# First chunk's normalised input: transposed on the TensorEngine through PSUM instead of by DMA, with the transpose counts and prologue load order adjusted to match

A Trainium2 kernel in raw Bass, reviewed for correctness before it was run.

## The reference

~~~python
import numpy as np
import jax
import jax.numpy as jnp
def _softmax(x, axis=-1):
    return jax.nn.softmax(x, axis=axis)
def _gelu(x):
    return jax.nn.gelu(x, approximate=True)
def _silu(x):
    return jax.nn.silu(x)
def _sigmoid(x):
    return jax.nn.sigmoid(x)
def _layernorm(x, axis=-1, eps=1e-05):
    m = jnp.mean(x, axis=axis, keepdims=True)
    v = jnp.var(x, axis=axis, keepdims=True)
    return (x - m) / jnp.sqrt(v + eps)
def _scatter_add(tgt, idx, src, axis=0):
    return tgt.at[idx].add(src)
def _segment_sum(src, seg, n):
    return jax.ops.segment_sum(src, seg, n)
kernel_name = 'mk_flamingo_gated_d1_seqx_r2_7b05c7'
def setup_inputs(seed: int=0):
    np.random.seed(seed)
    _w = jnp.asarray
    def _rec_inputs():
        import jax
        import jax.numpy as jnp
        _rk = jax.random.key(seed)
        x = 7.22e-05 + 1 * jax.random.normal(jax.random.fold_in(_rk, 1), (4, 2048, 512), jnp.float32)
        _lenS = 2048 - jax.random.randint(jax.random.fold_in(_rk, 7), (4,), 0, max(1, 2048 // 4) + 1, jnp.int32)
        _lenS2 = 154 - jax.random.randint(jax.random.fold_in(_rk, 8), (4,), 0, max(1, 154 // 4) + 1, jnp.int32)
        _ctx_1024P = jax.random.normal(jax.random.fold_in(_rk, 11), (4, 16, 512), jnp.float32)
        _ctx_1024c = jax.random.dirichlet(jax.random.fold_in(_rk, 511), 0.3 * jnp.ones((16,), jnp.float32), (4, 154))
        _ctx_1024t = jnp.einsum('bsk,bkd->bsd', _ctx_1024c, _ctx_1024P)
        _ctx_1024t = _ctx_1024t * jax.lax.rsqrt(jnp.mean(jnp.square(_ctx_1024t)) + 1e-12) * 0.953939
        ctx_1024 = 4.14335e-05 + 0.999786 * (_ctx_1024t + 0.3 * jax.random.normal(jax.random.fold_in(_rk, 611), (4, 154, 512), jnp.float32))
        _g = jax.random.normal(jax.random.fold_in(_rk, 9001), (2, 1), jnp.float32)
        _g = jnp.sign(_g) * jnp.maximum(jnp.abs(_g), 1.0) + (_g == 0) * 1.0
        g_xattn = _g[0]
        g_ffn = _g[1]
        return (x, ctx_1024, g_xattn, g_ffn)
    x, ctx_1024, g_xattn, g_ffn = _rec_inputs()
    def _L0_xattn_setup():
        import jax, jax.numpy as jnp
        import numpy as np
        N_EMBD = 512
        N_HEAD = 16
        key = jax.random.key(seed)
        ks = jax.random.split(key, 8)
        C = N_EMBD
        s = 1.0 / np.sqrt(C)
        return {'x': jax.random.normal(ks[0], (8, 512, C), jnp.float32), 'encoder_output': jax.random.normal(ks[1], (8, 288, C), jnp.float32), 'Wq': jax.random.normal(ks[2], (C, C), jnp.float32) * s, 'bq': jnp.zeros((C,), jnp.float32), 'Wkv': jax.random.normal(ks[3], (2 * C, C), jnp.float32) * s, 'bkv': jnp.zeros((2 * C,), jnp.float32), 'Wo': jax.random.normal(ks[4], (C, C), jnp.float32) * s, 'bo': jnp.zeros((C,), jnp.float32)}
    _L0_xattn_all = _L0_xattn_setup()
    _L0_xattn_in = {k: v for k, v in _L0_xattn_all.items() if k in ('Wq', 'bq', 'Wkv', 'bkv', 'Wo', 'bo')}
    del _L0_xattn_all
    def _L0_ffn_setup():
        import jax, jax.numpy as jnp
        import numpy as np
        EXP_W, MAN_W = (4, 3)
        EXP_MAC, MAN_MAC = (5, 10)
        B, S, D = (8, 1024, 512)
        H = 4 * D
        def float_quantize(x, exp, man):
            bias = 2 ** (exp - 1) - 1
            min_exp = 1 - bias
            max_val = (2.0 - 2.0 ** (-man)) * 2.0 ** bias
            ax = jnp.abs(x)
            e = jnp.floor(jnp.log2(jnp.where(ax > 0, ax, 1.0)))
            e = jnp.maximum(e, float(min_exp))
            scale = jnp.exp2(e - man)
            q = jnp.round(x / scale) * scale
            q = jnp.where(jnp.abs(q) > max_val, jnp.sign(x) * jnp.inf, q)
            return jnp.where(ax == 0, x, q)
        key = jax.random.key(seed)
        k = jax.random.split(key, 5)
        return {'x': jax.random.normal(k[0], (B, S, D), dtype=jnp.float32), 'w1': jax.random.normal(k[1], (H, D), dtype=jnp.float32) * 0.02, 'b1': jax.random.normal(k[2], (H,), dtype=jnp.float32) * 0.02, 'w2': jax.random.normal(k[3], (D, H), dtype=jnp.float32) * 0.02, 'b2': jax.random.normal(k[4], (D,), dtype=jnp.float32) * 0.02}
    _L0_ffn_all = _L0_ffn_setup()
    _L0_ffn_in = {k: v for k, v in _L0_ffn_all.items() if k in ('w1', 'b1', 'w2', 'b2')}
    del _L0_ffn_all
    return {'x': x, 'ctx_1024': ctx_1024, 'g_xattn': g_xattn, 'g_ffn': g_ffn, 'L0_xattn_Wq': _L0_xattn_in['Wq'], 'L0_xattn_bq': _L0_xattn_in['bq'], 'L0_xattn_Wkv': _L0_xattn_in['Wkv'], 'L0_xattn_bkv': _L0_xattn_in['bkv'], 'L0_xattn_Wo': _L0_xattn_in['Wo'], 'L0_xattn_bo': _L0_xattn_in['bo'], 'L0_ffn_w1': _L0_ffn_in['w1'], 'L0_ffn_b1': _L0_ffn_in['b1'], 'L0_ffn_w2': _L0_ffn_in['w2'], 'L0_ffn_b2': _L0_ffn_in['b2']}
def reference(x, ctx_1024, g_xattn, g_ffn, L0_xattn_Wq, L0_xattn_bq, L0_xattn_Wkv, L0_xattn_bkv, L0_xattn_Wo, L0_xattn_bo, L0_ffn_w1, L0_ffn_b1, L0_ffn_w2, L0_ffn_b2):
    import jax
    import jax.numpy as jnp
    def _L0_xattn_ref(x, encoder_output, Wq, bq, Wkv, bkv, Wo, bo):
        import jax, jax.numpy as jnp
        import numpy as np
        N_EMBD = 512
        N_HEAD = 16
        B, T, C = x.shape
        I = encoder_output.shape[1]
        H, D = (N_HEAD, C // N_HEAD)
        q = jnp.einsum('btc,oc->bto', x, Wq) + bq
        kv = jnp.einsum('bic,oc->bio', encoder_output, Wkv) + bkv
        k, v = (kv[..., :C], kv[..., C:])
        q = q.reshape(B, T, H, D).transpose(0, 2, 1, 3)
        k = k.reshape(B, I, H, D).transpose(0, 2, 1, 3)
        v = v.reshape(B, I, H, D).transpose(0, 2, 1, 3)
        att = jnp.einsum('bhtd,bhid->bhti', q, k) * (1.0 / np.sqrt(D))
        att = jax.nn.softmax(att, axis=-1)
        y = jnp.einsum('bhti,bhid->bhtd', att, v)
        y = y.transpose(0, 2, 1, 3).reshape(B, T, C)
        return jnp.einsum('btc,oc->bto', y, Wo) + bo
    def _L0_ffn_ref(x, w1, b1, w2, b2):
        import jax, jax.numpy as jnp
        import numpy as np
        EXP_W, MAN_W = (4, 3)
        EXP_MAC, MAN_MAC = (5, 10)
        B, S, D = (8, 1024, 512)
        H = 4 * D
        def float_quantize(x, exp, man):
            bias = 2 ** (exp - 1) - 1
            min_exp = 1 - bias
            max_val = (2.0 - 2.0 ** (-man)) * 2.0 ** bias
            ax = jnp.abs(x)
            e = jnp.floor(jnp.log2(jnp.where(ax > 0, ax, 1.0)))
            e = jnp.maximum(e, float(min_exp))
            scale = jnp.exp2(e - man)
            q = jnp.round(x / scale) * scale
            q = jnp.where(jnp.abs(q) > max_val, jnp.sign(x) * jnp.inf, q)
            return jnp.where(ax == 0, x, q)
        h = jax.nn.relu(jnp.einsum('bsd,hd->bsh', x, w1) + b1)
        hq = float_quantize(h, EXP_W, MAN_W)
        wq = float_quantize(w2, EXP_W, MAN_W)
        bq = float_quantize(b2, EXP_MAC, MAN_MAC)
        out = jnp.einsum('bsh,dh->bsd', hq, wq) + bq
        out = float_quantize(out, EXP_MAC, MAN_MAC)
        return out
    x = x + jnp.tanh(g_xattn[0]) * _L0_xattn_ref(_layernorm(x, axis=-1), ctx_1024, L0_xattn_Wq, L0_xattn_bq, L0_xattn_Wkv, L0_xattn_bkv, L0_xattn_Wo, L0_xattn_bo)
    x = x + jnp.tanh(g_ffn[0]) * _L0_ffn_ref(_layernorm(x, axis=-1), L0_ffn_w1, L0_ffn_b1, L0_ffn_w2, L0_ffn_b2)
    return x
_drawn_inputs = setup_inputs
def setup_inputs(seed=0):
    import zlib
    import numpy as np
    out = dict(_drawn_inputs(seed))
    spreads = {'L0_xattn_bq': (0.0, 0.498), 'L0_xattn_bkv': (0.0, 0.1), 'L0_xattn_bo': (0.0, 0.1)}
    factors = {'L0_ffn_b1': 4.458, 'L0_ffn_b2': 3.458}
    for name, (base, spread) in spreads.items():
        noise = np.random.default_rng([zlib.crc32(name.encode()), seed]).standard_normal(out[name].shape)
        drawn = base * np.exp(spread * noise) if base else spread * noise
        out[name] = jnp.asarray(drawn.astype(out[name].dtype))
    for name, factor in factors.items():
        out[name] = (out[name] * factor).astype(out[name].dtype)
    return out
~~~

## The kernel before

This version passed the check below.

Parts that the change does not touch are left out, as marked.

~~~python
from contextlib import ExitStack
import concourse.bass as bass
from concourse import mybir
F32 = mybir.dt.float32
F16 = mybir.dt.float16
F8 = mybir.dt.float8e4
U32 = mybir.dt.uint32
ALU = mybir.AluOpType
ACT = mybir.ActivationFunctionType
AX = mybir.AxisListType
ABSMAX = bass.bass_isa.ReduceOp.absmax
P = 128
C = 512
KT = C // P
NH, DH = 16, 32
GH = P // DH
HID = 2048
HT = HID // P
TILES = 4
CHUNK = TILES * P
SLOTS = 16
DMA = 16
XLOAD_AT = [-16, -15, -14, -13]
LN1_STAT_AT = [-15, -14, -13, -12]
LN1_APPLY_AT = [-14, -13, -12, -11]
XT_AT = [-13, -12, -11, -10]
Q_AT = [-8, -7, -5, -4]
QSTACK_AT = [-3, 3]
SCORE_AT = list(range(0, 16))
EXP_AT = list(range(1, 17))
VALUE_AT = list(range(2, 18))
RELOAD_AT = [5, 5, 6, 7]
RESID_AT = [6, 7, 9, 11]
YT_AT = [6, 10, 14, 18]
OUT_AT = [7, 11, 15, 19]
LN2_APPLY_AT = [8, 12, 16, 20]
X2T_AT = [9, 13, 17, 21]
FFN_PLACES = [2 * s + half for s in range(23, 23 + SLOTS) for half in range(2 if s % 4 == 3 else 1)]
HIDDEN_AT, FFN_AT = FFN_PLACES[:HT], FFN_PLACES[HT:]
STACK = 3
PASSES = ((0, 0), (0, 1), (1, 0))
XS = 256.0
LN_EPS = 1e-5
TINY = 1e-30
PROB_LOG = 8.317766166719343
def build(nc, x, ctx_t, g_xattn, g_ffn, wq_t, bq, wk_t, bk, wv_t, bv, wo_t, bo, w1_t, b1, w2_t, b2, out):
    NB, NK = ctx_t.shape[2], ctx_t.shape[3]
    NCH = x.shape[0] // CHUNK
    CPB = NCH // NB
    KR = GH * NK
    NJ = -(-KR // P)
# ... lines 52 to 54 left out
    VW = DH + 1
    GV = GH * VW
    HK = 2 * NK
    TW = P * NJ
    x_dram = x.rearrange("(n p) d -> n p d", p=P)
    out_dram = out.rearrange("(n p) d -> n p d", p=P)
    with ExitStack() as es:
        def sb(name, shape, dt):
            return es.enter_context(nc.sbuf_tensor(name, shape, dt))
        def sem(name):
            return es.enter_context(nc.semaphore(name))
# ... lines 66 to 113 left out
        WKV = 2 * KT * C
        CTX = KT * NB * NK
# ... lines 116 to 120 left out
        VST = 2 * 2 * GH * GV
# ... lines 122 to 127 left out
        def bank(name):
            return es.enter_context(nc.psum_tensor(name, [P, 512], F32))
        s_ps = es.enter_context(nc.psum_tensor("s_ps", [P, 2, 512], F32))
        t_ps = es.enter_context(nc.psum_tensor("t_ps", [P, 2, 512], F32))
        y_ps = bank("y_ps")
        acc = y_ps[:, 0:2 * GV].rearrange("p (a h d) -> p a h d", a=2, h=GH)
        f_ps = bank("f_ps")
        shared = [bank("shared0"), bank("shared1")]
        turned_view = t_ps[:].rearrange("p a n -> p (a n)")[:, 0:TW]
        score_view = s_ps[:, :, 0:HK].rearrange("p a (h k) -> p a h k", h=2)
        x_in = [sem(f"x_in{t}") for t in range(TILES)]
        resid_in = [sem(f"resid_in{t}") for t in range(TILES)]
        stored = [sem(f"stored{t}") for t in range(TILES)]
        q_in = [sem("q_in0"), sem("q_in1")]
        ln1_stats, ln1_rs, ln1_done = sem("ln1_stats"), sem("ln1_rs"), sem("ln1_done")
        ln2_stats, ln2_rs, ln2_done = sem("ln2_stats"), sem("ln2_rs"), sem("ln2_done")
        shared_out = sem("shared_out")
        x_hi_done, x_split = sem("x_hi_done"), sem("x_split")
        xt_in = [sem("xt_in0"), sem("xt_in1")]
        q_done, q_hi, q_lo = sem("q_done"), sem("q_hi"), sem("q_lo")
        scored, maxed, subtracted = sem("scored"), sem("maxed"), sem("subtracted")
        turned, exped, prob_lo = sem("turned"), sem("exped"), sem("prob_lo")
        valued, summed, inverted, y_done = sem("valued"), sem("summed"), sem("inverted"), sem("y_done")
        yt_turned, yt_hi = sem("yt_turned"), sem("yt_hi")
        o_done, resid_ready = sem("o_done"), sem("resid_ready")
        x2t_turned, x2t_hi = sem("x2t_turned"), sem("x2t_hi")
        hid_done, hid_moved = sem("hid_done"), sem("hid_moved")
        half_done, half_moved = sem("half_done"), sem("half_moved")
        ffn_done, ffn_moved, out_ready = sem("ffn_done"), sem("ffn_moved"), sem("out_ready")
        w_in = {n: sem("in_" + n) for n in ("bias", "bv", "small", "ctx", "wk", "wv", "wq", "wo")}
        w12_in = [sem("w12_in_a"), sem("w12_in_b"), sem("w12_in_c")]
        ident_ready, cleared, ones_set = sem("ident_ready"), sem("cleared"), sem("ones_set")
        chain = sem("chain")
        mags, amaxed = sem("mags"), sem("amaxed")
# ... lines 162 to 175 left out
        def run(stage_fn, at, i, s):
            for k, r in enumerate(at):
                if r % SLOTS == s and live(i - r // SLOTS):
                    stage_fn(i - r // SLOTS, k)
        def run_half(stage_fn, at, i, s, half):
            for k, r in enumerate(at):
                lag, place = divmod(r, 2 * SLOTS)
                if place == 2 * s + half and live(i - lag):
                    stage_fn(i - lag, k)
        def later(c, k=0):
            return not isinstance(c, int) or c * SLOTS + k > 0
        SHARED = (("q", Q_AT), ("y", YT_AT), ("o", OUT_AT), ("x2", X2T_AT))
        def shared_count(name, c, k):
            order = [n for n, _ in SHARED]
            slot, place = dict(SHARED)[name][k], order.index(name)
            ahead = [(slot - r - (order.index(other) > place)) // SLOTS for other, at in SHARED for r in at]
            if isinstance(c, int):
                return sum(min(max(c + 1 + n, 0), NCH) for n in ahead)
            return c * len(ahead) + (len(ahead) + sum(ahead))
        def shared_bank(name, c, k):
            count = shared_count(name, c if isinstance(c, int) else 4, k)
            return shared[count % 2][:]
        def last_chunk(c):
# ... lines 199 to 215 left out
        HALF = NB // 2 * NK
        KV_JOBS = ([("k", m, 0) for m in range(KT)] + [("v", 0, r) for r in range(2)]
                   + [("k", m, 1) for m in range(KT)] + [("v", b, r) for b in range(1, NB) for r in range(2)])
        K_DONE = 2 * KT + 2
        EARLY = len(KV_JOBS) - 6
# ... lines 221 to 227 left out
        WO_MAG, WO_SCALE, WO_HI, WO_LO = 1, 2, 4, 5
# ... lines 229 to 233 left out
        HALF_AT = [{j: 14 + (j + 1) // 2 for j in range(1 - half, HT, 2)} for half in range(2)]
        HALF_COLS = slice(0, CHUNK // 2)
# ... lines 236 to 264 left out
        def _(sp):
            def x_load(c, t):
                if later(c):
                    sp.wait_ge(x_split, (c - 1) * TILES + t + 1)
                sp.dma_start(xin[:, t, :], x_dram[c * TILES + t]).then_inc(x_in[t], DMA)
            def turn_x(c, t):
                wait_apart(sp, x_split, c * TILES + t + 1)
                if t == 0 and later(c):
                    wait_apart(sp, q_done, c * TILES)
                for part in range(2):
                    sp.dma_start_transpose(xT[:, part, :, t * P:t * P + P], x16[:, t % 2, part, :]
                                           ).then_inc(xt_in[t % 2], DMA)
            def q_stack(c, half):
                sp.wait_ge(q_lo, c * TILES + TILES)
                if later(c):
                    sp.wait_ge(scored, (c - 1) * SLOTS + (half + 1) * SLOTS // 2)
                else:
                    sp.wait_ge(part_lo, 2)
                cols = slice(half * CHUNK // 2, (half + 1) * CHUNK // 2)
                for g in range(GH):
                    for r in range(STACK):
                        sp.dma_start(qstack[DH * r:DH * r + DH, g:NH:GH, cols],
                                     qparts[DH * g:DH * g + DH, r // 2, :, cols]).then_inc(q_in[half], DMA)
            def reload(c, t):
                if not isinstance(c, int) or c >= 2:
                    sp.wait_ge(stored[t], (c - 1) * DMA)
                elif (c, t) == (0, 1):
                    for landed in k_in:
                        sp.wait_ge(landed, DMA * GH * STACK)
                elif (c, t) == (1, 0):
                    for landed in v_in:
                        sp.wait_ge(landed, DMA * len(pieces))
                sp.dma_start(resid[:, c % 2, t, :], x_dram[c * TILES + t]).then_inc(resid_in[t], DMA)
            def store(c, t):
                sp.wait_ge(out_ready, c * TILES + t + 1)
                sp.dma_start(out_dram[c * TILES + t], resid[:, c % 2, t, :]).then_inc(stored[t], DMA)
            def iteration(i, slots):
                for s in slots:
# ... lines 303 to 312 left out
                    if isinstance(i, int) and i == 0:
                        once(lambda t: reload(0, t), {1: 4, 2: 4, 3: 4}, i, s)
                    else:
                        run(reload, RELOAD_AT, i, s)
            def key_move(half):
                sp.wait_ge(kv_lo, KT if half == 0 else K_DONE)
                for g in range(GH):
                    for r in range(STACK):
# ... lines 321 to 324 left out
            def value_move(b):
                sp.wait_ge(kv_lo, KT + 2 if b == 0 else K_DONE + 2 * b)
                sp.wait_ge(ones_set, 1)
                for src, row, n, j, at, h, slot in pieces:
                    sp.dma_start(vals[j][at:at + n, b, :, slot, :],
                                 vst[b % 2][row:row + n, src, :, h].rearrange("p a g d -> p a (g d)")
                                 ).then_inc(v_in[b], DMA)
            def w1_load(n):
                if n == 0:
                    sp.wait_ge(part_lo, 1)
# ... lines 335 to 342 left out
            def w2_load(n):
                if n in (0, 2):
                    sp.wait_ge(w1_ready, 2 + n)
                else:
                    sp.wait_ge(w2_ready, n)
                place = W2_PLACE[n]
                sp.dma_start(stage[place], w2_t[:, 4 * n:4 * n + 4].rearrange("p k n -> p (k n)")
                             ).then_inc(w12_in[place], DMA)
            def prologue():
                for t in range(TILES):
                    x_load(0, t)
                for dst, src in ((bias_in[:, 0:4], bq), (bias_in[:, 4:8], bk)):
                    sp.dma_start(dst, src).then_inc(w_in["bias"], DMA)
                sp.dma_start(stage[2], wq_t).then_inc(w_in["wq"], DMA)
                sp.dma_start(ctx32, ctx_t.rearrange("p k b n -> p (k b n)")).then_inc(w_in["ctx"], DMA)
                sp.dma_start(stage[0], wk_t).then_inc(w_in["wk"], DMA)
                sp.dma_start(stage[1], wv_t).then_inc(w_in["wv"], DMA)
                sp.dma_start(bv32, bv.partition_broadcast(P)).then_inc(w_in["bv"], DMA)
                for dst, src in ((gates[:, 0:1], g_xattn.partition_broadcast(P)),
                                 (gates[:, 1:2], g_ffn.partition_broadcast(P)), (b1_sb[:], b1),
                                 (gbo[:], bo.partition_broadcast(P)), (y32[:, 0, :], b2.partition_broadcast(P))):
                    sp.dma_start(dst, src).then_inc(w_in["small"], DMA)
                for t in range(TILES):
                    turn_x(0, t)
                for t in range(TILES):
                    x_load(1, t)
                w1_load(0)
                sp.wait_ge(part_lo, 3)
                sp.dma_start(stage[0], wo_t).then_inc(w_in["wo"], DMA)
                q_stack(0, 0)
                w1_load(1)
                key_move(0)
                w1_load(2)
                reload(0, 0)
                value_move(0)
            prologue()
            grid(sp, iteration)
            for t in range(TILES):
                sp.wait_ge(stored[t], NCH * DMA)
        @block.tensor
        def _(pe):
            def product(dst, lhs, rhs, n_k):
# ... lines 385 to 389 left out
            def keys_values(n):
# ... lines 391 to 398 left out
                if kind == "k":
                    cols = slice(h * HALF, (h + 1) * HALF)
                    product(kv_bank(n)[:, 0:HALF], lambda a, k: wk[:, a, k, m * P:m * P + P],
                            lambda b, k: ctx[:, b, k, cols], KT).then_inc(kv_done, 1)
                else:
                    k0, q = m * NK + h * P, key_rows[h]
                    product(kv_bank(n)[0:q, :], lambda a, k: ctx[:, a, k, k0:k0 + q],
                            lambda b, k: wv[:, b, k, :], KT).then_inc(kv_done, 1)
            def bank_free(name, c, k):
                before = shared_count(name, c, k) - 2
                if not isinstance(before, int) or before > 0:
                    pe.wait_ge(shared_out, before)
            def turn4(dst, src):
                for k in range(KT):
                    last = pe.transpose(dst[:, k * P:k * P + P], src[:, k * P:k * P + P], ident[:])
                return last
            def query(c, m):
                if isinstance(c, int) and c == 0 and m == 0:
                    pe.wait_ge(part_lo, 1)
                bank_free("q", c, m)
                if m == 0:
                    for landed in xt_in:
                        pe.wait_ge(landed, (c + 1) * TILES * DMA)
                product(shared_bank("q", c, m), lambda a, k: wq[:, a, k, m * P:m * P + P],
                        lambda b, k: xT[:, b, k, :], KT).then_inc(q_done, 1)
            def score(c, s):
                t, g = divmod(s, GH)
                pe.wait_ge(q_in[t // 2], (c + 1) * DMA * GH * STACK)
                if later(c, s):
                    pe.wait_ge(subtracted, c * SLOTS + s)
                if isinstance(c, int) and c < 2 and s == 0:
                    pe.wait_ge(k_in[c], DMA * GH * STACK)
                    pe.wait_ge(kv_moved, EARLY)
                for h in range(GH):
                    last = pe.matmul(s_ps[:, h // 2, (h % 2) * NK:(h % 2 + 1) * NK],
                                     qstack[0:STACK * DH, g * GH + h, t * P:t * P + P],
                                     keys[0:STACK * DH, g * GH + h, c // CPB, :],
                                     start=True, stop=True)
                last.then_inc(scored, 1)
            def turn_scores(c, s):
                pe.wait_ge(subtracted, c * SLOTS + s + 1)
                if isinstance(c, int) and c == 0 and s == 0:
                    pe.wait_ge(cleared, 1)
                if later(c, s):
                    pe.wait_ge(exped, c * SLOTS + s)
                for j in range(NJ):
                    last = pe.transpose(turned_view[:, j * P:j * P + P], shifted[:, s % 2, j * P:j * P + P],
                                        ident[:])
                last.then_inc(turned, 1)
            def value(c, s):
                g = s % GH
                pe.wait_ge(prob_lo, c * SLOTS + s + 1)
                if later(c, s):
                    pe.wait_ge(summed, c * SLOTS + s)
                if isinstance(c, int) and c == 0 and s == 0:
                    pe.wait_ge(v_in[0], DMA * len(pieces))
                    pe.wait_ge(kv_moved, EARLY + 4)
                if isinstance(c, int) and c == 1 and s == 0:
                    for landed in v_in:
                        pe.wait_ge(landed, DMA * len(pieces))
                for j in range(NJ):
                    n, heads = rows_of[j], slice(head0[j], head0[j] + heads_of[j])
                    for part, parts in ((0, slice(0, 2)), (1, slice(0, 1))):
                        last = pe.matmul(acc[:, parts, heads, :], prob[0:n, s % 2, part, j * P:j * P + P],
                                         vals[j][0:n, c // CPB, parts, 0:heads_of[j], g * VW:(g + 1) * VW],
# ... lines 464 to 466 left out
            def turn_y(c, t):
                pe.wait_ge(y_done, c * SLOTS + (t + 1) * GH)
                bank_free("y", c, t)
                turn4(shared_bank("y", c, t), y32[:, t % 2, :]).then_inc(yt_turned, 1)
            def project(c, t):
                pe.wait_ge(shared_out, shared_count("y", c, t))
# ... lines 473 to 476 left out
            def turn_x2(c, t):
                pe.wait_ge(ln2_done, c * TILES + t + 1)
                bank_free("x2", c, t)
                turn4(shared_bank("x2", c, t), xn2).then_inc(x2t_turned, 1)
            def ffn_bank_free(c, n):
                def moved(m):
# ... lines 483 to 493 left out
                elif n == 0 or n > 2:
                    moved(n - 3 if n else -1)
                else:
                    pe.wait_ge(subtracted, NCH * SLOTS)
            def hidden(c, j):
                if j == 0:
                    pe.wait_ge(shared_out, shared_count("x2", c, TILES - 1))
                ffn_bank_free(c, j)
                cols = hidden_cols(c)
                product(ffn_bank(c, j)[:, cols], lambda a, k: w1[:, j // 4, a, k, j % 4 * P:j % 4 * P + P],
                        lambda b, k: x2T[:, c % 2, b, k, cols], KT).then_inc(hid_done, 1)
            def hidden_half(j):
                if j == 0:
                    pe.wait_ge(shared_out, shared_count("x2", 0, 1))
                    pe.wait_ge(kv_moved, len(KV_JOBS))
                else:
                    pe.wait_ge(half_moved, j)
                if j % 4 == 0:
# ... lines 512 to 527 left out
                    run_half(ffn_out, FFN_AT, i, s, 0)
                    late_kv(keys_values, i, s, 0)
                    once(hidden_half, HALF_AT[0], i, s)
                    run(turn_scores, EXP_AT, i, s)
                    run(score, SCORE_AT, i, s)
                    run(value, VALUE_AT, i, s)
                    run(query, Q_AT, i, s)
                    run_half(hidden, HIDDEN_AT, i, s, 1)
                    run_half(ffn_out, FFN_AT, i, s, 1)
                    late_kv(keys_values, i, s, 1)
                    once(hidden_half, HALF_AT[1], i, s)
                    run(turn_y, YT_AT, i, s)
                    run(project, OUT_AT, i, s)
                    run(turn_x2, X2T_AT, i, s)
            pe.wait_ge(ident_ready, 1)
            for m in range(KT):
                query(0, m)
            for n in range(EARLY):
                keys_values(n)
            grid(pe, iteration)
        @block.scalar
        def _(act):
            def hi_of(src, dst, scale, done):
                nc.scalar.activation(dst, src, ACT.Identity, scale=scale).then_inc(done, 1)
            def flat(ap):
                return ap.rearrange("p k n -> p (k n)")
            def prologue():
                for t in range(TILES):
                    x_hi(0, t)
                act.wait_ge(scaled, 1)
                hi_of(stage[2], flat(wq[:, 0]), sc[:, 2:3], part_hi)
                query_hi(0, 0)
                act.wait_ge(scaled, 2)
                hi_of(ctx32, flat(ctx[:, 0]), sc[:, 0:1], part_hi)
                query_hi(0, 1)
                hi_of(stage[0], flat(wk[:, 0]), sc[:, 1:2], part_hi)
                query_hi(0, 2)
                hi_of(stage[1], flat(wv[:, 0]), sc[:, 1:2], part_hi)
                query_hi(0, 3)
                act.wait_ge(w_in["small"], 5 * DMA)
                nc.scalar.activation(sc[:, 8:10], gates[:], ACT.Tanh).then_inc(gate_done, 1)
                for n in range(EARLY):
                    keys_values(n)
                    if n == WO_HI:
                        act.wait_ge(scaled, 3)
                        hi_of(stage[0], flat(wo[:, 0]), sc[:, 10:11], part_hi)
                    if n == W1_HI_JOB:
                        w1_hi_part(0)
            def keys_values(n):
                act.wait_ge(kv_moved, n + 1)
                kind, m, h = KV_JOBS[n]
                if kind == "k":
                    nc.scalar.copy(kst[:, 0, m, h * HALF:(h + 1) * HALF], kv32(n)[:, 0:HALF]).then_inc(kv_hi, 1)
                    return
                if m >= 2:
                    act.wait_ge(v_in[m - 2], DMA * len(pieces))
                if m == 0:
                    act.wait_ge(ones_set, 1)
                q = key_rows[h]
                nc.scalar.copy(vst[m % 2][0:q, h, 0, :, :, 0:DH].rearrange("p h g d -> p g h d"),
                               kv32(n)[0:q].rearrange("p (g h d) -> p g h d", g=KT, h=GH)).then_inc(kv_hi, 1)
            def w1_hi_part(n):
                act.wait_ge(scale1, n + 1)
                act.wait_ge(kv_done, K_DONE if n == 0 else len(KV_JOBS))
                if n == 3:
                    for landed in v_in:
                        act.wait_ge(landed, DMA * len(pieces))
                nc.scalar.activation(w1[:, n, 0].rearrange("p k n -> p (k n)"), stage[W1_PLACE[n]], ACT.Identity,
                                     scale=wsc[:, n, 0:1]).then_inc(w1_hi, 1)
            def w2_part(n):
                act.wait_ge(w12_in[W2_PLACE[n]], arrivals(W2_PLACE[n], True, n))
                nc.scalar.activation(w2[:, 4 * n:4 * n + 4, :].rearrange("p k n -> p (k n)"),
                                     stage[W2_PLACE[n]], ACT.Copy, saturate=False).then_inc(w2_ready, 1)
            def exps(c, s):
                act.wait_ge(turned, c * SLOTS + s + 1)
                if later(c, s - 1):
                    act.wait_ge(valued, c * SLOTS + s - 1)
                nc.scalar.activation(prob[:, s % 2, 0, :], turned_view, ACT.Exp, bias=prob_log[:, 0:1],
                                     scale=sc[:, 7:8])
                if later(c, s):
                    act.wait_ge(prob_lo, c * SLOTS + s)
                nc.scalar.activation(p32[:], turned_view, ACT.Exp, bias=prob_log[:, 0:1], scale=sc[:, 7:8]
                                     ).then_inc(exped, 1)
            def relu(c, j):
                wait_apart(act, hid_done, c * HT + j + 1)
                cols = hidden_cols(c)
                nc.scalar.activation(hT[:, j, cols], ffn_bank(c, j)[:, cols], ACT.Relu, bias=b1_sb[:, j:j + 1],
                                     scale=wsc[:, j // 4, 1:2], saturate=False).then_inc(hid_moved, 1)
            def relu_half(j):
                act.wait_ge(half_done, j + 1)
                if j == 0:
                    act.wait_ge(w2_ready, 2)
                nc.scalar.activation(hT[:, j, HALF_COLS], f_ps[:, HALF_COLS], ACT.Relu, bias=b1_sb[:, j:j + 1],
                                     scale=wsc[:, j // 4, 1:2], saturate=False).then_inc(half_moved, 1)
            def x_hi(c, t):
                act.wait_ge(ln1_done, c * TILES + t + 1)
                if later(c, t - 1):
                    act.wait_ge(xt_in[t % 2], (c * TILES + t // 2 * 2) * DMA)
                nc.scalar.copy(x16[:, t % 2, 0, :], xin[:, t, :]).then_inc(x_hi_done, 1)
            def query_hi(c, m):
                act.wait_ge(shared_out, shared_count("q", c, m))
                if m == 0 and later(c):
                    for half in range(2):
                        act.wait_ge(q_in[half], c * DMA * GH * STACK)
                nc.scalar.copy(qparts[:, 0, m, :], q32[:]).then_inc(q_hi, 1)
            def y_hi(c, t):
                act.wait_ge(yt_turned, c * TILES + t + 1)
                nc.scalar.copy(yT[:, 0, :, :], shared_bank("y", c, t).rearrange("p (k t) -> p k t", k=KT)).then_inc(yt_hi, 1)
            def x2_hi(c, t):
                act.wait_ge(x2t_turned, c * TILES + t + 1)
                nc.scalar.copy(x2T[:, c % 2, 0, :, t * P:t * P + P],
                               shared_bank("x2", c, t).rearrange("p (k t) -> p k t", k=KT)).then_inc(x2t_hi, 1)
            def iteration(i, slots):
                for s in slots:
# ... lines 642 to 644 left out
                    run(exps, EXP_AT, i, s)
                    run(x_hi, XT_AT, i, s)
                    run(query_hi, Q_AT, i, s)
                    run_half(relu, HIDDEN_AT, i, s, 1)
# ... lines 649 to 654 left out
            prologue()
            grid(act, iteration)
        @block.vector
        def _(dve):
# ... lines 659 to 671 left out
            def lo_of(src, hi, dst, scale, hi_sem, n, done):
                dve.wait_ge(hi_sem, n)
                nc.vector.scalar_tensor_tensor(dst, src, scale, hi, ALU.mult, ALU.subtract).then_inc(done, 1)
            def flat(ap):
                return ap.rearrange("p k n -> p (k n)")
# ... lines 677 to 699 left out
                                               ALU.mult, ALU.mult)
                nc.vector.scalar_tensor_tensor(sc[:, 7:8], pw[:, 10:11], 2.0 ** -28 * DH ** -0.5,
                                               pw[:, 11:12], ALU.mult, ALU.mult)
                link(nc.vector.tensor_scalar(sc[:, 3:4], rp[:, 10:11], 2.0 ** 14, None, ALU.mult))
            def prologue():
                for t in range(TILES + 1):
                    if t < TILES:
                        if t:
                            dve.wait_ge(ln1_stats, t)
                        ln1_stat(0, t)
                    if t:
                        ln1_apply(0, t - 1)
                dve.wait_ge(w_in["bias"], 2 * DMA)
                magnitude(1, bias_in[:, 0:4])
                magnitude(5, bias_in[:, 4:8])
                x_lo(0, 0)
                x_lo(0, 1)
                dve.wait_ge(w_in["wq"], DMA)
                magnitude(0, stage[2])
                x_lo(0, 2)
                q_scales()
                dve.wait_ge(w_in["ctx"], DMA)
                magnitude(2, ctx32)
                x_lo(0, 3)
                lo_of(stage[2], flat(wq[:, 0]), flat(wq[:, 1]), sc[:, 2:3], part_hi, 1, part_lo)
                dve.wait_ge(w_in["wk"], DMA)
                magnitude(3, stage[0])
                dve.wait_ge(w_in["wv"], DMA)
                magnitude(4, stage[1])
                dve.wait_ge(w_in["bv"], DMA)
                magnitude(6, bv32)
                query_out(0, 0)
                kv_scales()
                query_out(0, 1)
                lo_of(ctx32, flat(ctx[:, 0]), flat(ctx[:, 1]), sc[:, 0:1], part_hi, 2, part_lo)
                query_out(0, 2)
                lo_of(stage[0], flat(wk[:, 0]), flat(wk[:, 1]), sc[:, 1:2], part_hi, 3, part_lo)
                query_out(0, 3)
                nc.vector.tensor_scalar(bias_s[:, 4:8], bias_in[:, 4:8], sc[:, 3:4], None, ALU.mult)
# ... lines 739 to 757 left out
            def keys_values(n):
# ... lines 759 to 762 left out
                if kind == "k":
                    nc.vector.tensor_scalar(kv32(n)[:, 0:HALF], kv_bank(n)[:, 0:HALF], sc[:, 5:6],
                                            bias_s[:, 4 + m:5 + m], ALU.mult, ALU.add).then_inc(kv_moved, 1)
                else:
                    q = key_rows[h]
                    nc.vector.scalar_tensor_tensor(kv32(n)[0:q], kv_bank(n)[0:q], sc[0:q, 5:6], bv32[0:q],
# ... lines 769 to 785 left out
            def w1_lo_part(n):
                dve.wait_ge(w1_hi, n + 1)
                nc.vector.scalar_tensor_tensor(flat(w1[:, n, 1]), stage[W1_PLACE[n]], wsc[:, n, 0:1],
                                               flat(w1[:, n, 0]), ALU.mult, ALU.subtract).then_inc(w1_ready, 1)
            def row_max(c, s):
                dve.wait_ge(scored, c * SLOTS + s + 1)
                nc.vector.tensor_reduce(smax[:, s % 2, :].rearrange("p (a h) -> p a h", a=2), score_view,
                                        AX.X, ALU.max).then_inc(maxed, 1)
                dve.wait_ge(maxed, c * SLOTS + s + 1)
                if later(c, s - 1):
                    dve.wait_ge(turned, c * SLOTS + s - 1)
                nc.vector.tensor_tensor(
                    shifted[:, s % 2, 0:KR].rearrange("p (a h k) -> p a h k", a=2, h=2), score_view,
                    smax[:, s % 2, :].rearrange("p (a h) -> p a h", a=2).unsqueeze(3).to_broadcast([P, 2, 2, NK]),
                    ALU.subtract).then_inc(subtracted, 1)
            def normalise_y(c, s):
                t, g = divmod(s, GH)
                dve.wait_ge(valued, c * SLOTS + s + 1)
                nc.vector.tensor_reduce(ysum[:, s % 2], acc.rearrange("p a h d -> p h d a"), AX.X, ALU.add
                                        ).then_inc(summed, 1)
                dve.wait_ge(summed, c * SLOTS + s + 1)
                nc.vector.reciprocal(rden[:, s % 2, :], ysum[:, s % 2, :, DH]).then_inc(inverted, 1)
                dve.wait_ge(inverted, c * SLOTS + s + 1)
                if isinstance(c, int) and c == 0 and s in (0, GH):
                    dve.wait_ge(kv_lo, EARLY if s == 0 else len(KV_JOBS))
                if g == 0 and later(c, t - 1):
                    dve.wait_ge(yt_turned, c * TILES + t - 1)
                nc.vector.tensor_tensor(
                    y32[:, t % 2, g * P:g * P + P].rearrange("p (h d) -> p h d", h=GH), ysum[:, s % 2, :, 0:DH],
                    rden[:, s % 2, :].unsqueeze(2).to_broadcast([P, GH, DH]), ALU.mult).then_inc(y_done, 1)
            def finish(c, t):
                dve.wait_ge(ffn_done, c * TILES + t + 1)
                if later(c, t):
                    dve.wait_ge(out_ready, c * TILES + t)
                nc.vector.tensor_tensor(ffn16[:], ffn_bank(c, HT + t), bq2[:], ALU.add).then_inc(ffn_moved, 1)
                dve.wait_ge(ffn_moved, c * TILES + t + 1)
                tile_ = resid[:, c % 2, t, :]
                nc.vector.scalar_tensor_tensor(tile_, ffn16[:], sc[:, 9:10], tile_, ALU.mult, ALU.add
                                               ).then_inc(out_ready, 1)
            def x_lo(c, t):
                dve.wait_ge(x_hi_done, c * TILES + t + 1)
                nc.vector.tensor_tensor(x16[:, t % 2, 1, :], xin[:, t, :], x16[:, t % 2, 0, :], ALU.subtract
                                        ).then_inc(x_split, 1)
            def query_out(c, m):
                dve.wait_ge(q_done, c * TILES + m + 1)
                if later(c, m):
                    dve.wait_ge(q_lo, c * TILES + m)
                nc.vector.tensor_scalar(q32[:], shared_bank("q", c, m), sc[:, 6:7], bias_s[:, m:m + 1], ALU.mult, ALU.add
                                        ).then_inc(shared_out, 1)
            def y_lo(c, t):
                dve.wait_ge(yt_hi, c * TILES + t + 1)
                nc.vector.tensor_tensor(yT[:, 1, :, :], shared_bank("y", c, t).rearrange("p (k t) -> p k t", k=KT),
                                        yT[:, 0, :, :], ALU.subtract).then_inc(shared_out, 1)
            def x2_lo(c, t):
                dve.wait_ge(x2t_hi, c * TILES + t + 1)
                cols = slice(t * P, t * P + P)
                nc.vector.tensor_tensor(x2T[:, c % 2, 1, :, cols], shared_bank("x2", c, t).rearrange("p (k t) -> p k t", k=KT),
                                        x2T[:, c % 2, 0, :, cols], ALU.subtract).then_inc(shared_out, 1)
            def statistics(src, n, mv, own, done, c, t):
                nc.vector.bn_stats(bns[:, n, :], src).then_inc(own, 1)
                wait_apart(dve, own, c * TILES + t + 1)
                nc.vector.bn_aggr(mv, bns[:, n, :]).then_inc(done, 1)
            def ln1_stat(c, t):
                wait_apart(dve, x_in[t], (c + 1) * DMA)
                statistics(xin[:, t, :], 0, mv1[:, t, :], ln1_bn, ln1_stats, c, t)
            def ln1_apply(c, t):
                dve.wait_ge(ln1_rs, c * TILES + t + 1)
                nc.vector.tensor_scalar(xin[:, t, :], xin[:, t, :], mv1[:, t, 0:1], rs1[:, t, 1:2],
                                        ALU.subtract, ALU.mult).then_inc(ln1_done, 1)
            def residual(c, t):
                dve.wait_ge(o_done, c * TILES + t + 1)
# ... lines 857 to 862 left out
            def ln2_apply(c, t):
                dve.wait_ge(ln2_rs, c * TILES + t + 1)
                if later(c, t):
                    dve.wait_ge(x2t_turned, c * TILES + t)
                nc.vector.tensor_scalar(xn2[:], resid[:, c % 2, t, :], mv2[:, t, 0:1], rs2[:, t, 1:2],
                                        ALU.subtract, ALU.mult).then_inc(ln2_done, 1)
            def iteration(i, slots):
                for s in slots:
# ... lines 871 to 893 left out
        def _(pool):
# ... lines 895 to 923 left out
            def keys_values(n):
                pool.wait_ge(kv_hi, n + 1)
                kind, m, h = KV_JOBS[n]
                if kind == "k":
                    cols = slice(h * HALF, (h + 1) * HALF)
                    nc.gpsimd.tensor_tensor(kst[:, 1, m, cols], kv32(n)[:, 0:HALF], kst[:, 0, m, cols],
                                            ALU.subtract).then_inc(kv_lo, 1)
                else:
                    q = key_rows[h]
# ... lines 933 to 937 left out
            def probs(c, s):
                pool.wait_ge(exped, c * SLOTS + s + 1)
                nc.gpsimd.tensor_tensor(prob[:, s % 2, 1, :], p32[:], prob[:, s % 2, 0, :], ALU.subtract
                                        ).then_inc(prob_lo, 1)
# ... lines 942 to 972 left out
def kernel(x, ctx_1024, g_xattn, g_ffn, L0_xattn_Wq, L0_xattn_bq, L0_xattn_Wkv, L0_xattn_bkv, L0_xattn_Wo,
# ... lines 974 to 983 left out
    B, S, D = x.shape
# ... lines 985 to 1004 left out
    args = {n: nc.dram_tensor("in_" + n, a.shape, mybir.dt.from_np(a.dtype), kind="ExternalInput").ap()
            for n, a in arrays.items()}
    out = nc.dram_tensor("out_x", (B * S, D), F32, kind="ExternalOutput").ap()
# ... lines 1008 to 1011 left out
~~~

## The change

The prologue's path from the first four normalised tiles to the first query projection is meant to get shorter. Chunk 0 no longer goes through `x16` and the DMA transposes. The TensorEngine turns each fp32 tile into a PSUM bank that is idle at that time, ScalarE writes the fp16 high part into `xT`, and VectorE writes the low part. Later chunks keep the DMA path with their `xt_in` counts moved down by one chunk, and the first w1 load moves ahead of the chunk 1 input loads.

~~~diff
--- before.py
+++ after.py
@@ -142,8 +142,9 @@
         ln1_stats, ln1_rs, ln1_done = sem("ln1_stats"), sem("ln1_rs"), sem("ln1_done")
         ln2_stats, ln2_rs, ln2_done = sem("ln2_stats"), sem("ln2_rs"), sem("ln2_done")
         shared_out = sem("shared_out")
         x_hi_done, x_split = sem("x_hi_done"), sem("x_split")
+        first_turned = sem("first_turned")
         xt_in = [sem("xt_in0"), sem("xt_in1")]
         q_done, q_hi, q_lo = sem("q_done"), sem("q_hi"), sem("q_lo")
         scored, maxed, subtracted = sem("scored"), sem("maxed"), sem("subtracted")
         turned, exped, prob_lo = sem("turned"), sem("exped"), sem("prob_lo")
@@ -361,13 +362,11 @@
                 for dst, src in ((gates[:, 0:1], g_xattn.partition_broadcast(P)),
                                  (gates[:, 1:2], g_ffn.partition_broadcast(P)), (b1_sb[:], b1),
                                  (gbo[:], bo.partition_broadcast(P)), (y32[:, 0, :], b2.partition_broadcast(P))):
                     sp.dma_start(dst, src).then_inc(w_in["small"], DMA)
-                for t in range(TILES):
-                    turn_x(0, t)
+                w1_load(0)
                 for t in range(TILES):
                     x_load(1, t)
-                w1_load(0)
                 sp.wait_ge(part_lo, 3)
                 sp.dma_start(stage[0], wo_t).then_inc(w_in["wo"], DMA)
                 q_stack(0, 0)
                 w1_load(1)
@@ -411,15 +410,21 @@
             def turn4(dst, src):
                 for k in range(KT):
                     last = pe.transpose(dst[:, k * P:k * P + P], src[:, k * P:k * P + P], ident[:])
                 return last
+            def first_turn(t):
+                pe.wait_ge(ln1_done, t + 1)
+                turn4(early_banks[t], xin[:, t, :]).then_inc(first_turned, 1)
             def query(c, m):
                 if isinstance(c, int) and c == 0 and m == 0:
                     pe.wait_ge(part_lo, 1)
                 bank_free("q", c, m)
                 if m == 0:
-                    for landed in xt_in:
-                        pe.wait_ge(landed, (c + 1) * TILES * DMA)
+                    if later(c):
+                        for landed in xt_in:
+                            pe.wait_ge(landed, c * TILES * DMA)
+                    else:
+                        pe.wait_ge(x_split, TILES)
                 product(shared_bank("q", c, m), lambda a, k: wq[:, a, k, m * P:m * P + P],
                         lambda b, k: xT[:, b, k, :], KT).then_inc(q_done, 1)
             def score(c, s):
                 t, g = divmod(s, GH)
@@ -539,8 +544,10 @@
                     run(turn_y, YT_AT, i, s)
                     run(project, OUT_AT, i, s)
                     run(turn_x2, X2T_AT, i, s)
             pe.wait_ge(ident_ready, 1)
+            for t in range(TILES):
+                first_turn(t)
             for m in range(KT):
                 query(0, m)
             for n in range(EARLY):
                 keys_values(n)
@@ -552,9 +559,9 @@
             def flat(ap):
                 return ap.rearrange("p k n -> p (k n)")
             def prologue():
                 for t in range(TILES):
-                    x_hi(0, t)
+                    first_hi(t)
                 act.wait_ge(scaled, 1)
                 hi_of(stage[2], flat(wq[:, 0]), sc[:, 2:3], part_hi)
                 query_hi(0, 0)
                 act.wait_ge(scaled, 2)
@@ -618,12 +625,16 @@
                 if j == 0:
                     act.wait_ge(w2_ready, 2)
                 nc.scalar.activation(hT[:, j, HALF_COLS], f_ps[:, HALF_COLS], ACT.Relu, bias=b1_sb[:, j:j + 1],
                                      scale=wsc[:, j // 4, 1:2], saturate=False).then_inc(half_moved, 1)
+            def first_hi(t):
+                act.wait_ge(first_turned, t + 1)
+                nc.scalar.copy(xT[:, 0, :, t * P:t * P + P], early_banks[t].rearrange("p (k t) -> p k t", k=KT)
+                               ).then_inc(x_hi_done, 1)
             def x_hi(c, t):
                 act.wait_ge(ln1_done, c * TILES + t + 1)
-                if later(c, t - 1):
-                    act.wait_ge(xt_in[t % 2], (c * TILES + t // 2 * 2) * DMA)
+                if later(c, t - 1 - SLOTS):
+                    act.wait_ge(xt_in[t % 2], ((c - 1) * TILES + t // 2 * 2) * DMA)
                 nc.scalar.copy(x16[:, t % 2, 0, :], xin[:, t, :]).then_inc(x_hi_done, 1)
             def query_hi(c, m):
                 act.wait_ge(shared_out, shared_count("q", c, m))
                 if m == 0 and later(c):
@@ -711,17 +722,17 @@
                         ln1_apply(0, t - 1)
                 dve.wait_ge(w_in["bias"], 2 * DMA)
                 magnitude(1, bias_in[:, 0:4])
                 magnitude(5, bias_in[:, 4:8])
-                x_lo(0, 0)
-                x_lo(0, 1)
+                first_lo(0)
+                first_lo(1)
                 dve.wait_ge(w_in["wq"], DMA)
                 magnitude(0, stage[2])
-                x_lo(0, 2)
+                first_lo(2)
                 q_scales()
                 dve.wait_ge(w_in["ctx"], DMA)
                 magnitude(2, ctx32)
-                x_lo(0, 3)
+                first_lo(3)
                 lo_of(stage[2], flat(wq[:, 0]), flat(wq[:, 1]), sc[:, 2:3], part_hi, 1, part_lo)
                 dve.wait_ge(w_in["wk"], DMA)
                 magnitude(3, stage[0])
                 dve.wait_ge(w_in["wv"], DMA)
@@ -821,8 +832,13 @@
                 dve.wait_ge(ffn_moved, c * TILES + t + 1)
                 tile_ = resid[:, c % 2, t, :]
                 nc.vector.scalar_tensor_tensor(tile_, ffn16[:], sc[:, 9:10], tile_, ALU.mult, ALU.add
                                                ).then_inc(out_ready, 1)
+            def first_lo(t):
+                dve.wait_ge(x_hi_done, t + 1)
+                cols = slice(t * P, t * P + P)
+                nc.vector.tensor_tensor(xT[:, 1, :, cols], early_banks[t].rearrange("p (k t) -> p k t", k=KT),
+                                        xT[:, 0, :, cols], ALU.subtract).then_inc(x_split, 1)
             def x_lo(c, t):
                 dve.wait_ge(x_hi_done, c * TILES + t + 1)
                 nc.vector.tensor_tensor(x16[:, t % 2, 1, :], xin[:, t, :], x16[:, t % 2, 0, :], ALU.subtract
                                         ).then_inc(x_split, 1)
~~~

## The check

The check is the build for the chip, then a run in the instruction-level simulator with its race detector on. The run must end, and the outputs must be finite and agree with the reference within bounds. The ways it can end:

A. it passes
B. a data race: two accesses to the same memory (SBUF, PSUM or DRAM) that nothing orders, a PSUM bank conflict among them
C. a semaphore race: a wait that different increments can meet, or an increment or clear that is not ordered with a wait and can change what the wait sees
D. deadlock or hang: instructions wait on each other for ever, whether the build finds the cycle, the simulator stops, or the run times out
E. NaN or inf turns up in an output or on the way
F. wrong values: finite, but they differ from the reference by more than the check allows
G. a read of memory that was never written or still holds another tile's data, or an access out of bounds
H. the build refuses the kernel: no space, an operand or instruction that the hardware rules do not allow, or a check of the builder such as low-precision accumulation
I. the chip stops the program with an error

## The review, before the run

**PSUM banks (least trust).** `early_banks` is used but not defined in the diff or the visible code. The omitted lines after `EARLY` must define it, most likely as the key/value banks. It must hold at least four distinct `[P, 512]` fp32 access patterns.
- `score` waits for `kv_moved` at `EARLY` before it writes `s_ps`. `value` and `hidden_half` wait for later counts before they use `y_ps` and `f_ps`. That fits early banks whose first four are the two halves of `s_ps` and of `t_ps`.
- With distinct banks, PE writes bank t+1 while ACT reads bank t and DVE reads an older one. The Trainium skill's PSUM page makes a collision a matter of bank and quadrant, so these accesses do not meet.
- Inside one bank the order is `first_turned`, then `x_hi_done`, then `x_split`.
- Reuse by `keys_values` comes after `query(0, 0)` in PE order. That query executes `pe.wait_ge(x_split, TILES)`, so all four `first_lo` reads are over. The same wait covers any overlap with `shared`.

**xin.** PE reads it after `pe.wait_ge(ln1_done, t + 1)`, so the in-place normalise is complete. `x_load(1, t)` overwrites it after `x_split` reaches t+1. That count follows `first_lo(t)`, `first_hi(t)` and `first_turn(t)` through three semaphores. The last of four in-order transposes carries the increment.

**xT.** ACT and DVE write disjoint halves. `x_split` at 4 needs all four `first_lo`, each behind its `x_hi_done`, so both halves are complete before PE reads. All KT blocks and all 512 columns are filled. `turn_x(1, 0)` overwrites `xT` only after `q_done` reaches 4.

**xt_in counts.** Each `turn_x` adds 32 to one of two semaphores, so a chunk adds 64 to each. Chunk 0 now adds none.
- `query(1, 0)` waits for 1·4·16 = 64, and `query(2, 0)` for 128. Both are right.
- `x_hi(1, 0)` and `x_hi(1, 1)`: `later(1, t - 17)` gives -1 and 0, so there is no wait. These are the first uses of the two `x16` slots.
- `x_hi(1, 2)` and `x_hi(1, 3)` wait for 32, both parts of the tile that last used the slot. `x_hi(2, 0)` waits for 64.
- A later `turn_x` cannot fill these counts early. It waits for `x_split`, which follows that same `x_hi`. `turn_x(2, 0)` also waits for `q_done` 8.
- With a symbolic chunk, `later` is true and the formula is the same.

**x_hi_done and x_split.** Chunk 0 still adds four to each, so the `c * TILES + t + 1` waits in `x_lo` and `turn_x` and the `(c - 1) * TILES + t + 1` wait in `x_load` stay right.

**Deadlock.** DVE issues all `ln1_done` increments before `first_lo(0)`. PE needs those and `ident_ready`. ACT needs only PE for the four `first_hi`. DVE then reaches `q_scales` and the wq low part, which gives `part_lo` 1. SP's `w1_load(0)` waits for that count, and nothing on the way needs `x_load(1)`. The open point is where the omitted Pool code builds `ident`. If it stood behind the reduction of magnitude 0, PE and DVE would block each other. `ident_ready` already gated the first query, so an early build is likely.

**w1_load(0).** Its `part_lo` 1 wait still protects stage[2]. Only its order against `x_load(1)` changes, and the w12 arrival counts do not.

**Layouts and dtypes.** `turn4` followed by `rearrange("p (k t) -> p k t", k=KT)` is the pattern of `x2_hi` and `x2_lo`, and it gives the `[channel, k, token]` order that `xT` is read in. The DVE subtract has one PSUM input and one SBUF input. Both fp32 operands have precedent in `y32` and `xn2`.

**Written bits.** The transposes write all 512 columns. The key/value products that follow should begin with a start flag, as they already must when their banks are reused.

**Numerics.** The values are split into fp16 high and low after the transpose instead of before it. The result is the same.

**Closures.** `first_hi` and `first_lo` are defined before `prologue()` is called. One more semaphore fits.

Chances: A 87%, B 4%, C 1%, D 3%, E 0.5%, F 1.5%, G 1%, H 2%, I 0%.
Forecast: A.

## The result

The version passed the check.

## An earlier try

An earlier version of this change failed with a data race:

~~~text
RaceCondition: Single-core race (core 0)
WRITE(x16) without proper synchronization with prior op READ(x16) that updates xt_in0 to 16, but this WRITE only waited on xt_in0 >= 0. The prior op is SDMA packets on HWDGE queue of SP (qSPDynamicHW) engines 0,1,2,3,4,5,6,7,8,9,10,11,12,13,14,15 (#95 on engine 0).
Prior Instruction I-167 :  SP DmaTransposeAnt wait:S[q_done]>=4 out=[dt.float16@xT_set:[[4096, 128], [512, 4], [1, 128]]] in=[dt.float16@x16_set:[[2048, 128], [1, 512]]] tile_src_rows=16 tile_src_cols=128  update:S[xt_in0]+=16
Current Instruction I-6485 : ACT TensorCopy wait:S[ln1_done]>=7 out=[dt.float16@x16_set:[[2048, 128], [1, 512]]] in=[dt.float32@xin_set+1024:[[2048, 128], [1, 512]]]  update:S[x_hi_done]++1
~~~

From that version to this one:

~~~diff
--- before.py
+++ after.py
@@ -626,19 +626,19 @@
                     act.wait_ge(w2_ready, 2)
                 nc.scalar.activation(hT[:, j, HALF_COLS], f_ps[:, HALF_COLS], ACT.Relu, bias=b1_sb[:, j:j + 1],
                                      scale=wsc[:, j // 4, 1:2], saturate=False).then_inc(half_moved, 1)
             def first_hi(t):
                 act.wait_ge(first_turned, t + 1)
                 nc.scalar.copy(xT[:, 0, :, t * P:t * P + P], early_banks[t].rearrange("p (k t) -> p k t", k=KT)
                                ).then_inc(x_hi_done, 1)
             def x_hi(c, t):
                 act.wait_ge(ln1_done, c * TILES + t + 1)
-                if later(c, (t - 2) - SLOTS):
+                if later(c, t - 1 - SLOTS):
                     act.wait_ge(xt_in[t % 2], ((c - 1) * TILES + t // 2 * 2) * DMA)
                 nc.scalar.copy(x16[:, t % 2, 0, :], xin[:, t, :]).then_inc(x_hi_done, 1)
             def query_hi(c, m):
                 act.wait_ge(shared_out, shared_count("q", c, m))
                 if m == 0 and later(c):
                     for half in range(2):
                         act.wait_ge(q_in[half], c * DMA * GH * STACK)
                 nc.scalar.copy(qparts[:, 0, m, :], q32[:]).then_inc(q_hi, 1)
             def y_hi(c, t):
~~~

## Which parts matter

Each of these was run through the same check:

- the change without its part at lines 420 to 543 (from `for landed in xt_in:`) of the kernel before: deadlocked ("DeadlockException: Deadlock detected! / simulate(): machine quiescent with 41 timeline(s) still parked — deadlock: /   core 0 I-6372: parked on SemWait { wait: SyncWait { sync_type: semaphore, id: 123, ant_name: Some("first_turned"), wait_mode: sem_ge_imm, wait_value: Some(1), wait_reg: None }, receive_overhead_ns: 8 }")

## Why

**x16 is the place the runs decide.** Chunk 0 no longer uses `x16`, so its first users are chunk 1's tiles 0 and 1, one per slot. Tile 2 of chunk 1 is the first to use a slot again. `turn_x(1, 0)` may still be reading slot 0, and only `xt_in[0]` orders that read before the new write.

The final guard is `if later(c, t - 1 - SLOTS)`, and `later` tests `c * SLOTS + k > 0`. For c = 1 the sums for t = 0, 1, 2, 3 are -1, 0, 1, 2. Tiles 2 and 3 therefore wait, for (0·4 + 2)·16 = 32, which is both parts of one `turn_x`. Tiles 0 and 1 need no wait.

The earlier try had `(t - 2) - SLOTS`. For t = 2 that gives 16 + 0 - 16 = 0, which is not greater than 0, so the wait vanished.

The report fits that trip. `ln1_done` at 7 is 1·4 + 2 + 1, and `xin_set+1024` is 2·512. The DMA transpose that waits for `q_done` at 4 belongs to chunk 1, and the write had waited on `xt_in0` for 0 only. Nothing else ordered the two, as the report shows: the visible waits of `x_load(1, 2)` and `ln1_apply(1, 2)` name nothing that follows the transposes of chunk 1. Between the two versions shown only this guard differs, one raced and the other passed, so the guard is pinned down.

**The moved counts.** One `turn_x` adds 32 to one of two semaphores, so a whole chunk adds 64 to each. With chunk 0 adding none, `pe.wait_ge(landed, c * TILES * DMA)` asks 64 for chunk 1, which is exactly what chunk 1 adds. The old `(c + 1)` would ask 128 there. Chunk 2's transposes wait for `q_done` at 8, which only chunk 1's queries bring, so that would be a cycle (not run).

**Chunk 0's xT.** `first_hi` writes part 0 and increments `x_hi_done`. `first_lo` waits for that, writes part 1 and increments `x_split`. The first query executes `pe.wait_ge(x_split, TILES)`, so both parts of all four tiles are complete. `x_hi_done` would not count part 1's writes; `part_lo` at 1, which DVE raises after `first_lo(3)` in program order, would then be what follows them (not run). `turn_x(1, 0)` overwrites `xT` only after `q_done` reaches 4.

**Producer and consumer belong together.** In the run without the part at lines 420 to 543, the calls `first_turn(t)` are missing from the PE code. ACT's prologue begins with `first_hi(0)`, whose first step is the wait for `first_turned` at 1. No instruction in that program raises `first_turned`, so there is no holder, only a count that never comes. DVE then stops at `x_hi_done` in `first_lo(0)`, and `part_lo` never reaches 1 for SP's `w1_load(0)`. PE's `query(0, 0)` waits for the same `part_lo` before it reaches its `xt_in` wait.

**xin.** PE reads after `ln1_done` reaches t + 1, and `x_load(1, t)` overwrites after `x_split` reaches t + 1. That increment follows the transposes through `first_turned` and `x_hi_done`.

**Not settled.** `early_banks` is defined in left-out lines. The pass shows that its choice raised no race and no conflict in the simulator, but not which banks it names. The runs do not test the move of `w1_load(0)` alone. No timing is shown, so the gain is unknown.

## On a chip

The Trainium skill's PSUM page says the `has_written` bits are all set after `nrt_init` and persist between kernels of one process, and that a matmul without `first_mm` adds where a bit is set. Whether `pe.transpose` of these fp32 tiles sets that flag is not visible in the code, and `turn_y` and `turn_x2` rely on the same helper. No chip run is shown.

## The review in hindsight

The forecast was right. The step that decided it was counting the guard per tile: "`later(1, t - 17)` gives -1 and 0, so there is no wait", followed by the wait of 32 for tiles 2 and 3. That is exactly the place where the earlier try raced, and the arithmetic closes it without a run.

The ranking was less apt. The review gave least trust to the PSUM banks, for the good reason that `early_banks` could not be seen, and listed the `xt_in` counts as one check among several. It did not say how thin the guard's margin is: for tile 2 the sum is 1, and one less removes the wait. The two open points, the bank choice and how early `ident` is built, were marked as inferences. The pass shows neither caused a failure here.

## What to carry to other kernels

When a change takes the first trip off a shared path, every later count of a semaphore that the first trip no longer raises moves (here `xt_in`, while `x_hi_done` and `x_split` stayed), and so does the first trip that reuses a buffer. Recompute both the wait value and the guard that decides whether the wait is issued, and evaluate the guard with numbers for the first reuse of each slot. Here a guard one too strict dropped a single wait and became a race. A new semaphore also needs its incrementing calls in the program: the waits alone deadlocked.
